# A change to a kernel

A Trainium2 kernel in raw Bass. Each change is traced through the code before it is run; then its result is given, and at the end why.

## The inputs

The reference program's inputs, by name, type and shape:

~~~text
x: float32 [3125, 64]
src: int32 [53125]
dst: int32 [53125]
edge_attr_64: float32 [53125, 64]
edge_weight: float32 [53125]
node_vec1: float32 [3125, 1]
node_vec1_n2: float32 [3125, 1]
L1_gnn_qTrans: float32 [64, 64]
L1_gnn_kTrans: float32 [64, 64]
L1_gnn_vTrans: float32 [64, 64]
L2_gnn_W_self: float32 [64, 64]
L2_gnn_b_self: float32 [64]
L2_gnn_W_neigh: float32 [64, 64]
L2_gnn_b_neigh: float32 [64]
L3_gnn_ps_w: float32 [1, 64]
~~~

## The kernel

This version passes the check below. Parts that the changes do not touch are left out, as marked.

~~~python
import concourse.bass as bass
from concourse import mybir
from contextlib import ExitStack
F32, F16, BF16, I32 = mybir.dt.float32, mybir.dt.float16, mybir.dt.bfloat16, mybir.dt.int32
F8, I8 = mybir.dt.float8e4, mybir.dt.int8
SIZE = {F32: 4, I32: 4, F16: 2, BF16: 2, F8: 1, I8: 1}
ALU, ACT, AX = mybir.AluOpType, mybir.ActivationFunctionType, mybir.AxisListType
N, E, D = 3125, 53125, 64
P = 125
T = N // P
J = E // P
HEADS, HD = 4, D // 4
# ... lines 13 to 19 left out
C = T + 1
# ... lines 21 to 46 left out
def graph_net(nc, x, src, dst, edge_attr, edge_weight, cj, ci,
              wq, wk, wv, w_self, b_self, w_neigh, b_neigh, ps_w, out):
    ctx = ExitStack()
    with ctx:
# ... lines 51 to 109 left out
        arena = sb("arena", [L, -(-T * N // 2)])
# ... lines 111 to 191 left out
        zT = cv([CJ + 1, J // CJ, P])
        bad = cv([P, 5])
        zero_c = cv([P, 512])
        cv = Carver(runs_at)
        top_in, top_d = cv([P, NTOP]), cv([NTOP, NTOP])
        cv = Carver()
        agg = cv([P, NBANK * TB, M1])
        node_end = cv.at
        kvs = cv([P, T, 3 * D])
        hT = cv([D, T, P])
        cv = Carver(node_end)
        hT2 = cv([D + 2, T, P])
        cv = Carver(node_end)
        h_pair = cv([P, T, 2 * D], F16)
        h_pairT = cv([L, T, P], F16)
        wx_end = cv.at
        w_high = [dl_h[:, 0:3 * D], dl_h[:, 6 * D:8 * D]]
        w_low = [dl_h[:, 3 * D:6 * D], dl_h[:, 8 * D:10 * D]]
        cv = Carver(node_end + T * 3 * D + T * P)
        g_src, g_dst = cv([P, J], I32), cv([P, J], I32)
        g_srcf = cv([P, J])
        g_dstf, g_w, g_pa, g_z = cv([P, J]), cv([P, J]), cv([P, J]), cv([P, J])
        ea = cv([P, 2, CJ * D])
        node_i, node_f = cv([P, N], I32), cv([P, N])
        hit = cv([P, N])
        idx_s, idx_d = cv([P, 1], I32), cv([P, 1], I32)
        rows, rows_q = cv([P, 2 * D]), cv([P, D])
        qk, att, att2, msg = cv([P, D]), cv([P, HEADS]), cv([P, HEADS]), cv([P, M1])
        zeros = cv([P, 512])
        cv = Carver(arena.shape[1] - T * 2 * M1 - T * 3 * D - 8)
        edge_end = cv.at
        sums = cv([P, T, 2 * M1])
        parts = cv([P, T, 2, 3 * D], F16)
        cv = Carver()
        G1 = cv([L, 2, C, 3 * D])
        G1m = [cv([L, C, M1]), h_room[:, :].rearrange("p (c f) -> p c f", c=C)]
        logit, exps = cv([L, C, HEADS]), cv([L, C, HEADS])
        msg1 = cv([L, 2, C, 2 * M1], F16)
        prod = base_room[:, :].rearrange("p (c f) -> p c f", c=C)
        ohT = cv([P, 2, 2, C * L], BF16)
        ohd_words = cv([L, 2, CP * OW * 2], BF16)
        ohd = [ohd_words[:, g].rearrange("p (a r b) -> p a r b", a=CP, b=2) for g in range(2)]
        more_rows = cv([L, 2, C * L], BF16)
        assert cv.at <= edge_end
        rows_l1 = [rowbc, more_rows]
        cv = Carver()
        msgf = cv([L, 3, C, D])
        msg2 = cv([L, 2, C, 2 * D], F16)
        oht = [cv([L, C * L], F8) for _ in range(4)]
        assert cv.at >= wx_end
        kept_ohd = cv([L, (T + 1) // 2, CP * OW * 2], BF16)
        odd_words = [hl_room[:, CH2:2 * CH2].bitcast(BF16), base_room[:, :].bitcast(BF16)]
        odd_ohd = [w.rearrange("p (a r b) -> p a r b", a=CP, b=2) for w in odd_words]
        sums2 = cv([P, T, 2 * D])
        parts2 = cv([P, T, 2, D], F16)
        def pairs(lanes, n):
            return lanes.rearrange("p (a b) -> p a b", b=2).unsqueeze(2).to_broadcast([L, n // 2, OW, 2])
        def nodes(n):
            return rep2[:, :, :].unsqueeze(1).to_broadcast([L, n // 2, OW, 2])
        ps = ctx.enter_context(nc.psum_tensor("ps", [L, 8, 512], F32))
        def turned_ps(g, n):
            return ps[:, g, :].bitcast(F16)[:, 0:n * L].rearrange("p (t n) -> p t n", t=n)[:, :, 0:P]
        acc = ps[:, 2:2 + NBANK, :]
        EA_BLOCKS = -(-CJ * D // L)
        EA_GROUPS = [(c, a, min(4, EA_BLOCKS - a)) for c in range(J // CJ) for a in range(0, EA_BLOCKS, 4)]
        EA_FIRST, EA_RUN, EA_SQUARE, EA_END, EA_FLAG, EA_STD, EA_SORT = 4, 7, 10, 25, 28, 31, 36
        EA_BETWEEN = (36, 38, 41, 43, 46, 48, 51, 53, 56, 58, 61, 63, 66)
        EARLY = EA_FLAG // 4
        ea_v = edge_attr.rearrange("(p j) f -> p (j f)", p=P)
        class Sems(dict):
            def __missing__(self, name):
                self[name] = self[GENERAL[name]] if name in GENERAL else sem(name)
                return self[name]
        GENERAL = {"gen_step": "fast_step", "qk_step": "l1_step", "logit_ready": "l1_logit", "expd": "l1_exp",
                   "g_ea_in0": "l1_row00", "g_ea_in1": "l1_row01", "idx_ready": "l1_first", "msg_ready": "l1_ohT",
                   "hit_ready": "l1_gath", "scattered": "l1_scat", "acc_taken": "l1_sums", "g_in": "place_back",
                   "table_ready": "l1_rows", "g_second": "l1_agg", "ones_rows": "made_full", "taken_a": "made_taken",
                   "taken_v": "pair_turned", "bank_full": "pair_low", "gathered0": "l1_val", "gathered1": "l1_low", "gathered2": "l1_high",
                   "table_in": "rows_out", "g_ea_used": "turn_made", "g_free": "adj_used", "g_pool": "adj_mm", "g_pa_ready": "adj_taken"}
        S = Sems()
# ... lines 272 to 278 stand in the diff
        ENDS_AT = [0, 4, 8, 12, 16, 19, 22, T]
        CHUNKS = list(zip(ENDS_AT, ENDS_AT[1:]))
        assert len(CHUNKS) == NCH and max(b - a for a, b in CHUNKS) <= CH
        def width(c):
            return CHUNKS[c][1] - CHUNKS[c][0]
        PAST = NCH - 2
        CENTRED = 5 + PAST
        RING = 6
        OUT_PIECES = [(0, 14), (14, 20), (20, 23), (23, 24), (24, T)]
        BANKS = [0, 1, 6, 7]
        TURNED = [(0, 7), (7, HALF), (HALF, 20), (20, T)]
        MADE = {"l1": [(t, min(2, T - t)) for t in range(0, T, 2)], "l2": [(t, min(4, T - t)) for t in range(0, T, 4)]}
        MADE_BEFORE = {"l1": 0, "l2": len(MADE["l1"])}
        TURN = [(t, min(4, T - t)) for t in range(0, T, 4)]
        WAYS = "vavavav"
        PLAN = []
        for layer, per in (("l1", 2), ("l2", 4)):
            turned = [(layer + "_h", WAYS[g], a, n) for g, (a, n) in enumerate(TURN)]
            made = [[(layer + "_x", "v", t, min(per, a + n - t)) for t in range(a, a + n, per)] for a, n in TURN]
            PLAN.append(turned[0])
            for g in range(len(TURN)):
                PLAN += turned[g + 1:g + 2] + made[g]
        def turn(g):
            return sum(p[1] == PLAN[g][1] for p in PLAN[:g + 1])
        def made_by(g):
            return sum(p[0][2:] == "_x" for p in PLAN[:g + 1])
        def fill(layer, emit_h, emit_x):
            for g, (name, owner, first, n) in enumerate(PLAN):
                if name[:2] != layer:
                    continue
                if g >= len(BANKS):
                    nc.tensor.wait_ge(S["taken_" + PLAN[g - len(BANKS)][1]], turn(g - len(BANKS)))
                if name == layer + "_x":
                    h = PLAN.index(next(p for p in PLAN if p[0] == layer + "_h" and p[2] <= first < p[2] + p[3]))
                    nc.tensor.wait_ge(S["taken_" + PLAN[h][1]], turn(h))
                for k in range(n):
                    last = (emit_x if name == layer + "_x" else emit_h)(first + k, k, BANKS[g % len(BANKS)])
                last.then_inc(S["bank_full"], 1)
        def take(eng, me, layer, copy_h, use_x):
            for g, (name, owner, first, n) in enumerate(PLAN):
                if name == layer + "_h" and owner == me:
                    eng.wait_ge(S["bank_full"], g + 1)
                    copy_h(first, n, BANKS[g % len(BANKS)]).then_inc(S["taken_" + me], 1)
                if name == layer + "_x" and use_x is not None:
                    eng.wait_ge(S["bank_full"], g + 1)
                    if me == "v":
                        use_x(first, n, BANKS[g % len(BANKS)], made_by(g)).then_inc(S["taken_v"], 1)
                    else:
                        use_x(first, n, BANKS[g % len(BANKS)]).then_inc(S["high_made"], 1)
        def path(eng):
            eng.wait_ge(S["flag_ready"], 1)
            return eng.value_load(flag[0:1, 0:1], min_val=0, max_val=1)
        def one_hots_kept(eng):
            for u in range(2):
                for half in range(2):
                    eng.wait_ge(S[f"ohd_out{u}{half}"], 16 * ((T + 1 - u) // 2))
        LAST = 4
        KEPT = [0, 1, 2, 4]
        def kept_part(k):
            return sum(k >= a for a in KEPT) - 1
        ROOMS = 2
        SPREAD = 2
        def bank_of(m, q):
            return m + 4 if m < SPREAD and q % 2 else m
        def arrived(p, name, q, t, of=4):
            had = len(range(q, T, of)) if p == "l3" else 0
            return S[f"{name}{q}"], 16 * had + (t * 4 + (16 - 4 * (t % 4 if type(t) is int else q)))
        def tile_steps(eng, body, start=LAST, by=2):
            last = LAST
            for s in range(start):
                body(s, s % by, [k for k in range(last + 1) if k <= s])
            while (T - start) % by:
                body(start, start % by, range(last + 1))
                start += 1
            with eng.Fori(0, (T - start) // by) as i:
                for u in range(by):
                    body(i * by + (start + u), (start + u) % by, range(last + 1))
            for s in range(T, T + last):
                body(s, s % by, [k for k in range(last + 1) if s - k < T])
        def all_steps(body):
# ... lines 359 to 364 left out
        def _(sp):
# ... lines 366 to 409 left out
            def load_one_hots(p):
                ng = len(GROUPS[p])
# ... lines 412 to 426 left out
                if p == "l2":
# ... lines 428 to 430 left out
                if p == "l2":
                    kept(1)
                if p == "l2":
                    for k in range(2, (T + 1) // 2):
                        kept(k)
                sp.wait_ge(S["h_ready"], 2 if p == "l2" else 3)
# ... lines 437 to 443 left out
            with sp.If(way < 1):
# ... lines 445 to 505 left out
                load_one_hots("l2")
                sp.wait_ge(S["l2_scat"], T + 2)
                load_one_hots("l3")
# ... lines 509 to 533 left out
        def _(pool):
# ... lines 535 to 559 left out
            def gathers(n, p):
                k = 2 if p == "l1" else 1
                pool.wait_ge(S["table_in"], 16 * (n if p == "l0" else n + 1))
                with pool.Fori(0, J) as j:
                    pool.wait_ge(S["idx_ready"], n * J + 1 + j)
                    pool.sem_inc(S["gather_turn"], 1)
                    if p == "l1":
# ... lines 567 to 570 left out
            with pool.If(way < 1):
# ... lines 572 to 601 left out
                add_sums("l2")
                add_sums("l3")
            with pool.Else():
# ... lines 605 to 610 left out
                gathers(K0 + 1, "l1")
                gathers(K0 + 2, "l2")
                gathers(K0 + 3, "l3")
        @block.scalar
        def _(act):
# ... lines 616 to 622 left out
            def edge_layer(p):
                groups = GROUPS[p]
                ng = len(groups)
                if p == "l1":
# ... lines 627 to 630 left out
                def body(s, q, on):
# ... lines 632 to 640 left out
                    if p == "l1":
# ... lines 642 to 656 left out
                    elif 2 in on:
                        act.wait_ge(S[p + "_low"], s - 1)
                        for m in range(BY_VEC, ng):
                            act.wait_ge(S[p + "_gath"], (s - 2) * ng + (2 * ng + m + 1))
                            for k in range(groups[m]):
                                c = sum(groups[:m]) + k
                                last = act.activation(msgf[:, (s - 2) % 3, c, :], ps[:, bank_of(m, q), k * D:(k + 1) * D], ACT.Copy,
                                                      scale=wsl[:, (s - 2) * C + c:(s - 2) * C + c + 1, 0 if p == "l2" else 1])
# ... lines 665 to 669 left out
                    if 4 in on:
                        act.wait_ge(S[p + "_scat"], s - 1)
                        if p == "l1":
                            act.activation(sums[:, bass.ds(s - 4, 1), :], ps[0:P, RING + par, 0:2 * M1].unsqueeze(1),
                                           ACT.Copy).then_inc(S["l1_sums"], 1)
                        else:
                            act.activation(sums2[:, s - 4, :], ps[0:P, RING + par, 0:2 * D], ACT.Copy,
                                           scale=(coef if p == "l2" else norm)[:, s - 4:s - 3]).then_inc(S[p + "_sums"], 1)
                if p == "l1":
# ... lines 679 to 730 left out
            with act.If(way < 1):
# ... lines 732 to 813 left out
                def high_inputs(layer, to, first, w):
                    for j, (t, n) in enumerate(MADE[layer]):
                        act.wait_ge(S["made_full"], MADE_BEFORE[layer] + j + 1)
# ... lines 817 to 819 left out
                high_inputs("l1", parts, 0, 3 * D)
                edge_layer("l1")
# ... lines 822 to 826 left out
                high_inputs("l2", parts2, D, 2 * D)
                act.wait_ge(S["factors_ready"], 1)
                edge_layer("l2")
# ... lines 830 to 834 left out
                edge_layer("l3")
            with act.Else():
# ... lines 837 to 845 left out
                turned_h("l1", hT, None)
# ... lines 847 to 853 left out
                turned_h("l2", hT2, None)
# ... lines 855 to 857 left out
        def _(vec):
# ... lines 859 to 915 left out
            def gather_aggregate(p):
                n = taken[0]
                b = n * J
                k = 32 if p == "l1" else 16
                with vec.Fori(0, J) as j:
                    vec.wait_ge(S["scattered"], b + j + 1)
                    here, there, here_f = (g_src, g_dst, g_srcf) if p == "l1" else (g_dst, g_src, g_dstf)
# ... lines 923 to 931 left out
                    if p == "l2":
                        vec.tensor_scalar(msg[:, 0:D], rows[:, 0:D], g_w[:, bass.ds(j, 1)], None, ALU.mult).then_inc(S["msg_ready"], 1)
                    if p == "l3":
                        vec.tensor_scalar(msg[:, 0:D], rows[:, 0:D], g_pa[:, bass.ds(j, 1)], None, ALU.mult).then_inc(S["msg_ready"], 1)
                    if p == "l1":
# ... lines 937 to 970 left out
            def edge_layer(p, chain):
                ng = len(GROUPS[p])
                if p == "l1":
# ... lines 974 to 976 left out
                vec.sem_inc(S[p + "_low"], 2 if p == "l1" else 3)
# ... lines 978 to 1009 left out
                def layer23(s, q, on):
                    par = q % 2
                    if 2 in on:
                        vec.wait_ge(S[p + "_low"], s - 1)
                        c = 0
                        for m, n in enumerate(GROUPS[p][:BY_VEC]):
                            vec.wait_ge(S[p + "_gath"], (s - 2) * ng + (2 * ng + m + 1))
                            w = wsl[:, (s - 2) * C + c:(s - 2) * C + c + n, 0 if p == "l2" else 1]
# ... lines 1018 to 1024 left out
                    if p == "l2" and type(s) is int and s == T + 1:
                        vec.wait_ge(S["l2_added"], 2 * FRONT)
                        part_mean(0, FRONT)
                    if p == "l2" and type(s) is int and s == T + 2:
                        part_centre(0, FRONT)
                if p == "l1":
# ... lines 1031 to 1033 left out
                if p == "l1":
# ... lines 1035 to 1145 left out
            with vec.If(way < 1):
# ... lines 1147 to 1407 left out
                for j, (t, n) in enumerate(MADE["l1"]):
                    low_qkv(t, n, 4 + j % 4, j + 1).then_inc(S["made_taken"], 1)
                vec.sem_inc(S["parts_ready"], 1)
                edge_layer("l1", fast)
# ... lines 1412 to 1422 left out
                for j, (t, n) in enumerate(MADE["l2"]):
                    self_and_low(t, n, 4 + j % 4, MADE_BEFORE["l2"] + j + 1).then_inc(S["made_taken"], 1)
# ... lines 1425 to 1429 left out
                edge_layer("l2", fast)
# ... lines 1431 to 1437 left out
                edge_layer("l3", fast)
            steps[0], n_norms[0] = before
            with vec.Else():
# ... lines 1441 to 1451 left out
                vec.wait_ge(S["g_pool"], 2)
                gen(vec.tensor_copy(node_f, node_i))
                for c in range(J // CJ):
                    vec.wait_ge(S[f"g_ea_in{c % 2}"], 16 * (c // 2 + 1))
                    ea_c = ea[:, c % 2].rearrange("p (j f) -> p j f", j=CJ)
                    gen(vec.tensor_tensor(ea_c, ea_c, psw[:, :].unsqueeze(1).to_broadcast([P, CJ, D]), ALU.mult))
                    vec.tensor_reduce(g_z[:, c * CJ:(c + 1) * CJ], ea_c, AX.X, ALU.add).then_inc(S["g_ea_used"], 1)
                vec.wait_ge(S["g_ea_used"], J // CJ)
                vec.sem_inc(S["g_free"], 1)
                gather_aggregate("deg")
                gen(vec.tensor_scalar(deg[:, :], agg[:, 0:T, 0], 1.0, None, ALU.max))
                degree_norm()
                vec.tensor_scalar(base[:, :, :], h[:, :, :], ALPHA, None, ALU.mult)
                gen(vec.tensor_scalar(coef[:, :], norm[:, :], 1 - ALPHA, None, ALU.mult))
                for it in range(K0):
                    vec.tensor_tensor(h[:, :, :], h[:, :, :], per_node(norm), ALU.mult).then_inc(S["table_ready"], 1)
                    gather_aggregate("l0")
                    gen(vec.tensor_tensor(h[:, :, :], agg[:, 0:T, 0:D], per_node(coef), ALU.mult))
                    gen(vec.tensor_tensor(h[:, :, :], h[:, :, :], base[:, :, :], ALU.add))
                step(vec.tensor_tensor(xs[:, :, :], xs[:, :, :], h[:, :, :], ALU.add))
                layer_norm(0)
                turned_h("l1", hT, copied_qkv)
                vec.wait_ge(S["taken_v"], turn(max(g for g, p in enumerate(PLAN) if p[0] == "l1_x")))
                vec.sem_inc(S["table_ready"], 1)
                gather_aggregate("l1")
                vec.sem_inc(S["g_second"], 1)
                gen(vec.tensor_scalar(agg[:, 0:T, D:M1], agg[:, 0:T, D:M1], 1e-8, None, ALU.add))
                gen(vec.reciprocal(agg[:, 0:T, D:M1], agg[:, 0:T, D:M1]))
                attention_sum()
                layer_norm(1)
                vec.wait_ge(S["w2_ps"], 1)
                vec.wait_ge(S["cleared"], 2)
                gen(vec.tensor_copy(w2[0:D, :], ps[0:D, 5, 0:2 * D]))
                vec.sem_inc(S["g_second"], 1)
                vec.wait_ge(S["ones_rows"], 1)
                turned_h("l2", hT2, self_and_neighbours)
                vec.wait_ge(S["taken_v"], turn(max(g for g, p in enumerate(PLAN) if p[0] == "l2_x")))
                vec.sem_inc(S["table_ready"], 1)
                gather_aggregate("l2")
                gen(vec.tensor_copy(coef[:, :], rdeg[:, :]))
                add_sums()
                layer_norm(2, weight=cjs)
                vec.sem_inc(S["table_ready"], 1)
                gather_aggregate("l3")
                gen(vec.tensor_copy(coef[:, :], cis[:, :]))
                add_sums()
                vec.sem_inc(S["out_ready"], 1)
        @block.tensor
        def _(pe):
            passes = [0]
            def gather_aggregate(p):
                w = WIDTH[p]
                b = passes[0] * J
                if passes[0]:
                    pe.wait_ge(S["acc_taken"], passes[0])
                for q in range(NBANK):
                    pe.matmul(acc[0:P, q, :], zeros[:, 0:P], zeros, start=True, stop=True)
                with pe.Fori(0, J) as j:
                    pe.wait_ge(S["msg_ready"], b + 1 + j)
                    pe.wait_ge(S["hit_ready"], b + 1 + j)
                    for t in range(T):
                        last = pe.matmul(acc[0:P, t // TB, (t % TB) * M1:(t % TB) * M1 + w],
                                         hit[:, t * P:(t + 1) * P], msg[:, 0:w], start=False, stop=True,
                                         skip_group_check=True)
                    last.then_inc(S["scattered"], 1)
                passes[0] += 1
            def attention_inputs():
                pe.wait_ge(S["h_ready"], 1)
                fill("l1", lambda t, k, b: pe.transpose(ps[0:D, b, k * P:(k + 1) * P], h[:, t, :], ident[0:P, 0:P]),
                     lambda t, k, b: pe.matmul(ps[0:P, b, k * 3 * D:(k + 1) * 3 * D], hT[:, t, :], wqkv[:, :], start=True, stop=True))
            def layer2_inputs(n):
                pe.wait_ge(S["h_ready"], n)
                pe.wait_ge(S["ones_rows"], 1)
                fill("l2", lambda t, k, b: pe.transpose(ps[0:D, b, k * P:(k + 1) * P], h[:, t, :], ident[0:P, 0:P]),
                     lambda t, k, b: pe.matmul(ps[0:P, b, k * 2 * D:(k + 1) * 2 * D], hT2[:, t, :], w2[:, :], start=True, stop=True))
            def edge_layer(p, n_parts):
                groups = GROUPS[p]
                ng = len(groups)
                w = 3 * D if p == "l1" else D
                m1 = 2 * M1 if p == "l1" else 2 * D
                pe.sem_inc(S[p + "_gath"], 2 * ng)
                pe.sem_inc(S[p + "_scat"], 2)
                pe.wait_ge(S["parts_ready"], n_parts)
                def gather1(t, par, m, c, n):
                    if m == 0:
                        pe.wait_ge(S["l1_ohT"], t + (ROOMS + 1))
                    prev = m - RING + 1 + ng if m >= RING else max(k for k in range(ng) if k % RING == m) + 1
                    pe.wait_ge(S["l1_rows"], t * ng + prev)
                    for k in range(c, c + n):
                        o = (k - c) * w
                        for i in range(2):
                            rhs = parts[:, k, i, D:3 * D] if k < T else \
                                parts[:, bass.ds(t, 1), i, D:3 * D].rearrange("p t f -> p (t f)")
                            pe.matmul(ps[:, m % RING, o:o + 2 * D], ohT[:, par, 0, k * L:(k + 1) * L], rhs,
                                      start=(i == 0), stop=(i == 1))
                        for i in range(2):
                            rhs = parts[:, bass.ds(t, 1), i, 0:D].rearrange("p t f -> p (t f)")
                            last = pe.matmul(ps[:, m % RING, o + 2 * D:o + w], ohT[:, par, 1, k * L:(k + 1) * L], rhs,
                                             start=(i == 0), stop=(i == 1))
                    last.then_inc(S["l1_gath"], 1)
                def gather23(t, q, m, c, n):
                    if m == 0:
                        pe.wait_ge(*arrived(p, "oht_in", q, t))
                    if p == "l3" and m == BY_VEC and type(t) is int and t == 0:
                        pe.wait_ge(S["parts_ready"], n_parts + 1)
                    if m >= BY_VEC:
                        pe.wait_ge(S[p + "_last_rows"], t * BY_ACT + (m - BY_VEC + 1))
                    elif m >= SPREAD:
                        pe.wait_ge(S[p + "_rows"], t * BY_VEC + (m + 1))
                    elif not (type(t) is int and t == 0):
                        pe.wait_ge(S[p + "_rows"], (t - 1) * BY_VEC + (m + 1))
                    for k in range(c, c + n):
                        o = (k - c) * w
                        for i in range(2):
                            rhs = parts2[:, k, i, :] if k < T else parts2[:, bass.ds(t, 1), i, :].rearrange("p t f -> p (t f)")
                            last = pe.matmul(ps[:, bank_of(m, q), o:o + D], oht[q][0:P, k * L:(k + 1) * L], rhs,
                                             start=(i == 0), stop=(i == 1))
                    last.then_inc(S[p + "_gath"], 1)
                def scatter1(t, par):
                    pe.wait_ge(S[f"l1_ohd{par}"], t * 8 + (16 - 8 * par))
                    pe.wait_ge(S["l1_low"], t + 3)
                    pe.wait_ge(S["l1_sums"], t + 1)
                    for k in range(C):
                        last = pe.matmul(ps[:, RING + par, 0:m1], ohd[par][:, k // 2, :, k % 2], msg1[:, par, k, :],
                                         start=(k == 0), stop=(k == C - 1))
                    last.then_inc(S["l1_scat"], 1)
                def scatter23(t, q, pair_no):
                    par = q % 2
                    if par:
                        pe.wait_ge(*arrived(p, "odd_in", q, t))
                        words = odd_ohd[q // 2]
                    else:
                        if p == "l2" and type(t) is int and t // 2 in KEPT:
                            part = kept_part(t // 2)
                            pe.wait_ge(S[f"kept{part}"], 16 * ((KEPT + [(T + 1) // 2])[part + 1] - t // 2))
                        words = kept_ohd[:, bass.ds(pair_no, 1)].rearrange("p k (a r b) -> p (k a) r b", a=CP, b=2)
                    pe.wait_ge(S[p + "_low"], t + 4)
                    pe.wait_ge(S[p + "_sums"], t + 1)
                    for k in range(C):
                        last = pe.matmul(ps[:, RING + par, 0:m1], words[:, k // 2, :, k % 2], msg2[:, par, k, :],
                                         start=(k == 0), stop=(k == C - 1))
                    last.then_inc(S[p + "_scat"], 1)
                def layer1(s, par, on):
                    c = 0
                    for m, n in enumerate(groups):
                        if 1 in on:
                            gather1(s - 1, 1 - par, m, c, n)
                        if 4 in on and m == RING - 1:
                            scatter1(s - 4, par)
                        c += n
                def layer23(s, q, on, pair_no):
                    if 4 in on:
                        scatter23(s - 4, q, pair_no)
                    c = 0
                    for m, n in enumerate(groups):
                        if 1 in on:
                            gather23(s - 1, (q + 3) % 4, m, c, n)
                        c += n
                if p == "l1":
                    tile_steps(pe, layer1)
                else:
                    quad_steps(pe, layer23)
            pe.wait_ge(S["pool_step"], 13)
            pe.wait_ge(S["psw2_in"], 32)
            def edge_turn(g):
                c, first, n = EA_GROUPS[g]
# ... lines 1618 to 1659 left out
            with pe.If(way < 1):
# ... lines 1661 to 1775 left out
                def node_inputs(layer, n):
# ... lines 1777 to 1786 left out
                    w = 3 * D if layer == "l1" else 2 * D
                    for j, (t, k) in enumerate(MADE[layer]):
# ... lines 1789 to 1791 left out
                        if j >= 4:
                            pe.wait_ge(S["made_taken"], MADE_BEFORE[layer] + j - 3)
# ... lines 1794 to 1800 left out
                node_inputs("l1", 0)
                edge_layer("l1", 1)
                node_inputs("l2", 1)
                edge_layer("l2", 2)
                edge_layer("l3", 3)
            with pe.Else():
# ... lines 1807 to 1812 left out
                gather_aggregate("l1")
# ... lines 1814 to 1820 left out
                gather_aggregate("l2")
                gather_aggregate("l3")
# ... lines 1823 to 1840 left out
~~~

## The check

Each version is built for the chip and then run in the instruction-level simulator with its race detector on. The run must end, and the outputs must be finite and agree with the reference within bounds. A version can fail by a data race, a semaphore race, a deadlock, NaN or inf, wrong values, a read of memory that it has not written, or a refusal by the build. The simulator fills memory that was never written with NaN and refuses most reads of bytes that still belong to an earlier tile.

## Change 1, to the kernel above

~~~diff
--- before.py
+++ after.py
@@ -272,7 +272,7 @@
         block = ctx.enter_context(nc.Block())
         PASSES = ["deg"] + ["l0"] * K0 + ["l1", "l2", "l3"]
         WIDTH = {"deg": 1, "l0": D, "l1": M1, "l2": D, "l3": D}
-        GROUPS = {"l1": [2] * (C // 2), "l2": [6, 6, 6, 8], "l3": [6, 6, 6, 8]}
+        GROUPS = {"l1": [2] * (C // 2), "l2": [7, 7, 6, 6], "l3": [7, 7, 6, 6]}
         BY_VEC, BY_ACT = 3, 1
         FRONT = 20
         ENDS = ((0, FRONT), (FRONT, T))
~~~

### Trace

1. The diff has one hunk, on the `GROUPS` line. The "l2" and "l3" lists go from [6, 6, 6, 8] to [7, 7, 6, 6]; "l1" stays. Touched: the widths of gather groups m = 0, 1 and 3 in PSUM banks 0, 1, 4, 5 (m = 0, 1) and 3 (m = 3); the chunk ranges of `parts2`, `oht`, `wsl` and `msgf`; the split of work between the vector and scalar engines; and every use of `GROUPS[p]` with its semaphores `_gath`, `_rows`, `_last_rows`.

2. Does the list still cover all chunks? T = 3125 // 125 = 25, so C = 26. The old sum is 26 and the new sum is 7+7+6+6 = 26. Ranges before: 0..5, 6..11, 12..17, 18..25. Ranges after: 0..6, 7..13, 14..19, 20..25. `gather23` takes k in range(c, c + n), and `layer23` adds n to c, so every chunk is gathered once.

3. Does each group fit one bank? `o = (k - c) * w` with w = 64. The widest new group writes columns 0..447 of 512, and the others 0..383. The old eight-chunk group filled 512 exactly. The limit of 512 fp32 for a matmul output holds, and no output crosses a bank.

4. Are the accumulation bits safe? For each k, i = 0 has start and i = 1 follows immediately on the same 64 columns. The next chunk's start clears the bank's bits, but the previous pair is already complete and its data is not cleared, as the Trainium skill's PSUM page states. Seven pairs behave like six.

5. Semaphore counts: ng = 4 before and after, and BY_VEC = 3, BY_ACT = 1 still add up to it. `pe.sem_inc(S[p + "_gath"], 2 * ng)` gives 8. At s = 2 the vector engine waits for 9, 10, 11 and the scalar engine for 12. PE's increments for t = 0 reach 9, 10, 11, 12. Middle, s = 12: the waits are 49..52, and PE's groups of t = 10 give exactly 8 + 40 + 1..4. Last, s = 26 (t = 24): the waits are 105..108, against 8 + 96 + 1..4. Each group has one increment, on its last matmul, whatever n is.

6. Bank reuse: for m = 2 PE waits on `_rows` at t*3 + 3; for m < 2, (t-1)*3 + m + 1, with banks alternating 0/4 and 1/5; for m = 3, `_last_rows` at t + 1. These count groups, not chunks. The initial credits of `_rows` and `_last_rows` are in lines left out, but ng and BY_VEC, from which they could depend, are unchanged. A wider m = 0 read stays inside the same bank and finishes before its own increment.

7. Does the scalar engine follow the split? `for k in range(groups[m])` and `c = sum(groups[:m]) + k` give c = 20..25 for m = 3, reading `ps` columns 0..383, all written by PE in this group. It writes msgf 20..25. The vector loop runs over `GROUPS[p][:BY_VEC]` with `w = wsl[..., (s - 2) * C + c:(s - 2) * C + c + n, ...]`; its ranges should be 0..6, 7..13, 14..19. Its remaining lines 1018 to 1024 are left out, as is the producer of msg2, so a literal 18 there cannot be checked.

8. The sharpest question is the early start of layer 3. PE starts `edge_layer("l3", 3)` after `parts_ready` 3 and waits for one more only at `m == BY_VEC and ... t == 0`. FRONT = 20, so the front piece holds tiles 0..19. Groups 0..2 now read k = 0..19, where before they read 0..17. Is 19 inside? Yes: `ENDS = ((0, FRONT), (FRONT, T))` makes 0..19 the first piece. Chunks 20..24 and the own-tile chunk k = 25 all lie in m = 3, behind the second wait. The boundary is met exactly, with no slack.

9. Does the front rewrite of `parts2` after layer 2 meet a late layer-2 gather? `part_centre(0, FRONT)` is called at s = T + 2, after the vector engine has waited for m = 0..2 of t = 24. Group 3 of t = 24 now reads 20..24; before, it read 18..24, overlapping the front piece. The overlap shrinks, while reads of 18 and 19 move to group 2, which the vector wait at s = T + 1 covers.

10. The one-hot side: `arrived` is waited at m == 0 and `oht[q]` holds all 26 chunks, so column slices of k move nowhere. SP's release of those rooms uses `ng = len(GROUPS[p])`, unchanged. The general path uses no `GROUPS`.

11. Weighing: no failure follows from the printed lines. The riskiest new access is the read of `parts2` 18 and 19 by group 2 of layer 3's first tile, closed by `FRONT = 20` with the wait on `parts_ready`. The remainder is a fixed chunk number in an unprinted line. The forecast is a pass.

Verdict before the run: it passes the check (chance of passing: 86 in 100).

### Result

The version failed with a data race.

~~~text
RaceCondition: Single-core race (core 0)
READ(arena) without proper synchronization with prior op WRITE(arena) which is DVE instruction #1072, but this READ is only synchronized with DVE instructions through #1070.
Prior Instruction I-5944 : DVE TensorTensor out=[dt.float16@arena_set+74560:[[78126, 125], [128, 4], [1, 64]]] in=[dt.float32@ps_set+3648:[[4096, 125], [128, 4], [1, 64]], dt.float16@arena_set+74496:[[78126, 125], [128, 4], [1, 64]]] op=AluOpType.subtract  update:S[made_taken]++1
Current Instruction I-11280 :  PE Matmult out=[dt.float32@ps_set+832:[[4096, 128], [1, 64]]] in=[dt.float16@arena_set+74560:[[78126, 125], [1, 64]], dt.float8e4@arena_set+34816:[[156252, 125], [1, 128]]] start_tensor_calc=False stop_tensor_calc=True tile_size=(128, 128) tile_position=(0, 0) 
~~~

## Trying a fix

The matmul writes `ps` at 832 = 512 + 5 * 64: bank 1, sixth chunk of m = 1. With seven chunks in m = 0 that is k = 12, operand i = 1. The prior subtract reads `ps` from 3648 = 7 * 512 + 64, bank 7, so j = 3 of `MADE["l2"]`, which writes tiles 12..15 of `parts2`. The last printed `made_taken` wait, at j = 6, counts j = 0..2 only: tiles 0..11. At t = 0, groups m < SPREAD skip the `_rows` wait. The old [6, 6, ...] read exactly 0..11 there; the new "l2" list adds 12 and 13. `parts_ready` evidently does not order them. The repair must wait for the producers of each early group's chunks; doing so in the skipped branch keeps the split and the early start. Step 8 examined only layer 3's start.

~~~diff
--- before.py
+++ after.py
@@ -1561,4 +1561,6 @@
                     elif not (type(t) is int and t == 0):
                         pe.wait_ge(S[p + "_rows"], (t - 1) * BY_VEC + (m + 1))
+                    elif p == "l2":
+                        pe.wait_ge(S["made_taken"], MADE_BEFORE["l2"] + sum(a < c + n for a, _ in MADE["l2"]))
                     for k in range(c, c + n):
                         o = (k - c) * w
~~~

For m = 1, c + n = 14, so the wait is 13 + 4 = 17, which is j = 3; m = 0 waits for 15. The vector engine makes these increments on completion and later ones follow in order, so no semaphore race arises. All `made_full` work precedes the wait, so no deadlock is expected. Groups 2 and 3 need the same last j as before. The remaining risk is layer 3's front, where 12 and 13 likewise move into m = 1, and unprinted consumers with fixed chunk numbers. Chance of passing: 84 in 100.

The patched version passed the check.

The run confirms that ordering the low-half writes before layer 2's early groups closes the race; the patched version was not run on a chip. The patch cures the fault and keeps the [7, 7, 6, 6] split. Group 1 of the first tile can no longer start before j = 3 is done. For group 0 the wait for 15 adds nothing, because `node_inputs` already waited for 16. The remark on `parts_ready` rests on left-out lines.

## Why change 1 failed

A read must be ordered by waits, direct or through another engine, after the completed write of every chunk it takes. In `node_inputs`, `made_taken` is waited for only to free a bank, so it trails the newest writes. The old groups 0 and 1 ended at tile 11, exactly where that wait ends. Group 2 first waits for `l2_rows` >= 3, which likely protected tile 12 onwards; the increments that raise it to 3 lie in left-out lines.

The `parts_ready` increment for layer 2 is not printed; it is likely a bare `vec.sem_inc`, as printed for layer 1. The Trainium skill's PSUM page says that a sequencer's increment is no completion signal, so a chip could read stale low halves (not run).

The trace in hindsight. Step 6 went wrong by omission; what step 8 states of layer 3 holds, but it asked too little. Step 6 gave the threshold for m < 2 as "(t-1)*3 + m + 1" and treated it only as bank reuse. The printed guard `elif not (type(t) is int and t == 0)` takes that wait away from the first tile, so the reads of `parts2` by groups 0 and 1 there rest on what PE waited for earlier.

Step 8 asked which tiles are ready only for layer 3 and its `FRONT` boundary. The same question for layer 2's first tile would have set the new end of group 1, tile 13, beside `MADE_BEFORE[layer] + j - 3`.

Step 11 therefore named the wrong riskiest access. The counts of steps 2, 3 and 5 recount correctly.

To carry over. When a change moves the boundaries between groups that read a shared table, check in every layer which completed writes the waits before and in the first trip cover, chunk by chunk. Do not count a bare sequencer increment as completion of the writes before it, unless its engine first waited for those writes to complete.
